# A change to a kernel

A Trainium2 kernel in raw Bass. Each change is traced through the code before it is run; then its result is given, and at the end why.

## The inputs

From the reference program:

~~~python
kernel_name = 'mk_seq_preln_d1_jaxref_r4_e393f2'
~~~

The reference program's inputs, by name, type and shape:

~~~text
L0_attn_x: float32 [32, 512, 256]
L0_attn_W_dq: float32 [64, 256]
L0_attn_W_uq: float32 [256, 64]
L0_attn_W_dkv: float32 [64, 256]
L0_attn_W_uk: float32 [256, 64]
L0_attn_W_uv: float32 [256, 64]
L0_attn_W_o: float32 [256, 256]
L0_ffn_weight: float32 [256, 256]
L0_ffn_aux_weight1: float32 [256, 256]
L0_ffn_aux_weight2: float32 [256, 256]
L0_ffn_bias: float32 [256]
~~~

## The kernel

This version passes the check below.

~~~python
from contextlib import ExitStack
import concourse.bass as bass
from concourse import mybir
F32 = mybir.dt.float32
BF16 = mybir.dt.bfloat16
ALU = mybir.AluOpType
ACT = mybir.ActivationFunctionType
P = 128
NH, HS = 16, 16
HQ = 4
NQ = NH // HQ
PARTS = 6
ROWS = PARTS * HS
Q_PART = (0, 0, 1, 1, 0, 2)
K_PART = (0, 1, 0, 1, 2, 0)
PAIRS = 5
UNITS = 9
HALF = P // 2
EPS = 1e-5
MASKED = -3.0e38
FILLS = (
    (0, 0, "A xT0"), (0, 1, "A xT1"), (0, 2, "A down"), (0, 3, "M 0"), (0, 3, "A qk0"), (0, 4, "A qk1"),
    (1, 0, "A qk2"), (1, 1, "A qk3"), (1, 3, "M 1"), (1, 3, "D y0"), (1, 4, "D y1"),
    (2, 0, "D y2"), (2, 1, "D y3"), (2, 2, "A v0"), (2, 3, "M 2"), (2, 4, "A v1"),
    (3, 1, "D xT0"), (3, 2, "D xT1"), (3, 3, "M 3"), (3, 3, "D f0"), (3, 4, "D f1"),
)
MID_SLOTS = [(0, 4), (1, 0), (1, 1), (1, 2)]
LOW_SLOTS = [(0, 4), (1, 0), (1, 1), (1, 2)]
Y_SLOTS = [f[:2] for f in FILLS if f[2][:3] == "D y"]
A_FILLS = [f[2] for f in FILLS if f[2][0] == "A"]
D_FILLS = [f[2] for f in FILLS if f[2][0] == "D"]
def block_kernel(nc, x, w_down, w_uq, w_uqT, w_uk, w_dq, w_uv, w_oT, w_1T, w_a1, w_a2, bias, out):
    NB, T, C = x.shape
    NT = T // P
    CT = C // P
    L = w_uk.shape[1]
    SCALE = float(HS) ** -0.5
    assert (NT, CT, L) == (4, 2, 64)
    def known(k):
        return isinstance(k, int)
    def fills(k):
        return [f[2] for f in FILLS if not (f[2][0] == "A" and known(k) and k == NB - 1)
                and not (f[2][0] == "D" and known(k) and k == 0)]
    def fill_no(k, name):
        if known(k) and k == -1:
            return A_FILLS.index(name)
        base = len(A_FILLS)
        if known(k) and k == 0:
            return base + fills(0).index(name)
        base += len(fills(0))
        if known(k) and k == NB:
            return base + len(FILLS) * (NB - 2) + len(fills(NB - 1)) + D_FILLS.index(name)
        return (k - 1) * len(FILLS) + base + fills(k).index(name)
    def wait(eng, sem, value):
        if not known(value) or value > 0:
            eng.wait_ge(sem, value)
    def wait_apart(eng, sem, value, passed):
        eng.wait_ge(sem, value)
        if not known(value):
            eng.sem_inc(passed, 1)
    with ExitStack() as ctx:
        def sb(name, shape, dt=F32):
            return ctx.enter_context(nc.sbuf_tensor(name, shape, dt))
        def pb(name, shape, dt=F32):
            return ctx.enter_context(nc.psum_tensor(name, shape, dt))
        def sem(name):
            return ctx.enter_context(nc.semaphore(name))
        wd = sb("wd", [P, CT, P])
        wuq = sb("wuq", [P, CT, L])
        wuk = sb("wuk", [P, CT, L])
        wdq = sb("wdq", [L, C])
        wuv = sb("wuv", [P, CT, L])
        woT = sb("woT", [P, CT, C])
        w1T = sb("w1T", [P, CT, C])
        wa1 = sb("wa1", [P, CT, C])
        wa2 = sb("wa2", [P, CT, C])
        gqk = sb("gqk", [L, L])
        m1T = sb("m1T", [P, CT, C])
        wf = sb("wf", [P, CT, C])
        wq = sb("wq", [P, C])
        wk = sb("wk", [P, C])
        wv = sb("wv", [P, C])
        bias_b = sb("bias_b", [P, 2, C])
        ident = sb("ident", [P, P])
        ident_b = sb("ident_b", [P, P], BF16)
        causal = sb("causal", [P, T])
        after = sb("after", [P, 2, P], BF16)
        half = sb("half", [P, NT])
        xin = sb("xin", [P, NT, C])
        xres = sb("xres", [P, NT, C])
        stats = sb("stats", [P, NT, 6])
        mv = sb("mv", [P, NT, 2])
        ve = sb("ve", [P, NT])
        rstd = sb("rstd", [P, NT])
        shift = sb("shift", [P, NT])
        nshift = sb("nshift", [P, NT])
        xn = sb("xn", [P, NT, C])
        xnT = sb("xnT", [P, CT, T])
        downT = sb("downT", [P, T])
        qk = [sb(f"qk{j}", [P, T]) for j in range(4)]
        qpart = [sb(f"qpart{i}", [P, T // HALF, 2, HALF], BF16) for i in range(3)]
        kpart = [sb(f"kpart{i}", [P, 2, T], BF16) for i in range(3)]
        rest = [[sb(f"{n}rest{g}", [P, T]) for g in range(2)] for n in "qk"]
        qs = [sb(f"qs{i}", [P, NH // 2, T // HALF, 2, HALF], BF16) for i in range(2)]
        ks = [sb(f"ks{i}", [P, NH, T], BF16) for i in range(2)]
        vv = [sb(f"vv{i}", [P, NT, NH, 32]) for i in range(2)]
        NM = HQ // 2 * (T // HALF)
        mx = sb("mx", [P, NQ, NM])
        scrap = sb("scrap", [P, 2, T], BF16)
        nm = sb("nm", [P, 2, 3, NM], BF16)
        nr = sb("nr", [P, 2, 2, NM])
        nmT = sb("nmT", [3 * NM, 2, P], BF16)
        probs = [sb(f"probs{u}", [P, 2, T]) for u in range(PAIRS)]
        yT = sb("yT", [P, NQ, T])
        rden = sb("rden", [P, 2, NH])
        yb = sb("yb", [P, NT, C])
        x1 = sb("x1", [P, NT, C])
        stats2 = sb("stats2", [P, NT, 6])
        mv2 = sb("mv2", [P, NT, 2])
        ve2 = sb("ve2", [P, NT])
        rstd2 = sb("rstd2", [P, NT])
        shift2 = sb("shift2", [P, NT])
        nshift2 = sb("nshift2", [P, NT])
        xn2 = sb("xn2", [P, NT, C])
        xn2T = sb("xn2T", [P, CT, T])
        hb = sb("hb", [P, 2, 2, C])
        xo = sb("xo", [P, 2, 2, C])
        st_ps = pb("st_ps", [P, 2, 2, T])
        s_ps = pb("s_ps", [P, 2, T])
        pv_ps = pb("pv_ps", [P, T])
        sh_ps = pb("sh_ps", [P, T])
        sh_bf = sh_ps[:].bitcast(BF16)
        w_in = sem("w_in")
        dve_passed = sem("dve_passed")
        pool_passed = sem("pool_passed")
        consts = sem("consts")
        tri0 = sem("tri0")
        prep_mm = sem("prep_mm")
        prep_out = sem("prep_out")
        x_in = sem("x_in")
        r_in = sem("r_in")
        stat1, mv1 = sem("stat1"), sem("mv1")
        pool1 = sem("pool1")
        xn_ok = sem("xn_ok")
        filled = sem("filled")
        emptied = sem("emptied")
        hi_ok = sem("hi_ok")
        rest_ok = sem("rest_ok")
        mid_ok = sem("mid_ok")
        low_ok = sem("low_ok")
        stacked = sem("stacked")
        s_full = sem("s_full")
        s_read = sem("s_read")
        neg = sem("neg")
        max_in = [sem(f"max_in{i}") for i in range(2)]
        st_full = sem("st_full")
        exp_ok = sem("exp_ok")
        pv_ok = sem("pv_ok")
        yT_ok = sem("yT_ok")
        rden_ok = sem("rden_ok")
        x1_ok = sem("x1_ok")
        stat2, mv2_ok = sem("stat2"), sem("mv2_ok")
        pool2 = sem("pool2")
        xn2_ok = sem("xn2_ok")
        th_ok = sem("th_ok")
        xo_ok = sem("xo_ok")
        xo_out = [sem(f"xo_out{i}") for i in range(2)]
        N_W = 12
        block = ctx.enter_context(nc.Block())
        def programme(eng, prelude, step, tail):
            prelude()
            step(-1, 3, 1)
            for s in range(4):
                step(0, s, 0)
            with eng.Fori(0, (NB - 4) // 2) as i:
                for odd in range(2):
                    for s in range(4):
                        step(i * 2 + 1 + odd, s, 1 - odd)
            for k in range(NB - 3, NB):
                for s in range(4):
                    step(k, s, k % 2)
            step(NB, 0, 0)
            tail()
        def has(k, s):
            if not known(k):
                return True, True, True
            n = 4 * k + s
            return 0 <= n - 1 < NQ * NB, 0 <= n < NQ * NB, 0 <= n + 1 < NQ * NB
        def has_pv(k, s):
            return not known(k) or 0 <= 4 * k + s - 2 < NQ * NB
        def has_batch(b):
            return not known(b) or 0 <= b < NB
        def jobs(k):
            if not known(k):
                return True, True
            return 0 <= k < NB - 1, 1 <= k < NB
        def step_fills(k, s, u):
            if known(k) and k in (-1, NB):
                return []
            return [f[2] for f in FILLS if f[:2] == (s, u) and f[2] in fills(k)]
        def part(which, i, g):
            return (qpart[i][:, :, g, :], kpart[i][:, g, :])[which]
        def as_part(which, v):
            return (v.rearrange("p (j q) -> p j q", q=HALF), v)[which]
        @block.sync
        def _(sp):
            def load_x(b):
                wait(sp, xn_ok, b)
                sp.dma_start(xin[:], x[b].rearrange("(t p) c -> p t c", p=P)).then_inc(x_in, 16)
            def load_res(b):
                sp.dma_start(xres[:], x[b].rearrange("(t p) c -> p t c", p=P)).then_inc(r_in, 16)
            def stack_parts(b, par, which):
                stack, order = ((qs, Q_PART), (ks, K_PART))[which]
                if which == 0:
                    wait(sp, st_full, (b - 1) * (PAIRS * NQ))
                for r, p in sorted(enumerate(order), key=lambda a: a[1]):
                    sp.wait_ge((hi_ok, mid_ok, low_ok)[p], b * 4 + 2 * (which + 1))
                    sp.dma_start(stack[par][HS * r:HS * (r + 1)], (qpart, kpart)[which][p][:])\
                        .then_inc(stacked, 16)
            def max_rows(k, s, par):
                sp.wait_ge(emptied, fill_no(k, f"M {s}") + 1)
                sp.dma_start(qs[par][ROWS:ROWS + 3, 2 * s:2 * (s + 1)], nmT[:, s % 2, :])\
                    .then_inc(max_in[s % 2], 16)
            def store(b, f):
                sp.wait_ge(xo_ok, b * 2 + (f + 1))
                sp.dma_start(out[b, 2 * f * P:2 * (f + 1) * P, :].rearrange("(t p) c -> p t c", p=P),
                             xo[:, f]).then_inc(xo_out[f], 16)
            def prelude():
                load_x(0)
                for dst, src in ((wd, w_down), (wuq, w_uq), (wuk, w_uk), (wuv, w_uv), (woT, w_oT),
                                 (w1T, w_1T), (wa1, w_a1), (wa2, w_a2)):
                    sp.dma_start(dst[:], src.rearrange("(t p) n -> p t n", p=P)).then_inc(w_in, 16)
                sp.dma_start(wdq[:], w_dq).then_inc(w_in, 16)
                for t in range(2):
                    sp.dma_start(bias_b[:, t, :], bias.partition_broadcast(P)).then_inc(w_in, 16)
                sp.wait_ge(consts, 1)
                sp.dma_start(wq[0:L, :], w_uqT).then_inc(w_in, 16)
                load_x(1)
                stack_parts(0, 0, 0)
                stack_parts(0, 0, 1)
            def step(k, s, par):
                _, mt, _ = has(k, s)
                a, d = jobs(k)
                if s == 0 and mt:
                    if has_batch(k + 2):
                        load_x(k + 2)
                    if d:
                        load_res(k - 1)
                if s == 1 and a:
                    stack_parts(k + 1, 1 - par, 0)
                if mt:
                    max_rows(k, s, par)
                if s == 1 and a:
                    stack_parts(k + 1, 1 - par, 1)
                if s == 3 and d:
                    store(k - 1, 0)
                    store(k - 1, 1)
            def tail():
                load_res(NB - 1)
                store(NB - 1, 0)
                store(NB - 1, 1)
                for f in range(2):
                    sp.wait_ge(xo_out[f], 16 + 16 * NB)
            programme(sp, prelude, step, tail)
        @block.gpsimd
        def _(pool):
            passed = pool_passed
            def prelude():
                for t in (wk, wv, wq, ident, ident_b, causal, after):
                    nc.gpsimd.memset(t[:], 0.0)
                for i in range(2):
                    for t in (qs[i], ks[i], vv[i]):
                        nc.gpsimd.memset(t[:], 0.0)
                nc.gpsimd.memset(half[:], -0.5).then_inc(tri0, 1)
                pool.wait_ge(tri0, 1)
                for i in range(2):
                    nc.gpsimd.memset(ks[i][ROWS:ROWS + 3, :, :], 1.0).then_inc(tri0, 1)
                    pool.wait_ge(tri0, i + 2)
                for i in range(2):
                    nc.gpsimd.memset(vv[i][:, :, :, HS:HS + 1], 1.0)
                for t in (ident, ident_b):
                    nc.gpsimd.affine_select(out=t[:], in_=t[:], compare_op=ALU.not_equal, fill=1.0, base=0,
                                            pattern=[[-1, P]], channel_multiplier=1)
                nc.gpsimd.affine_select(out=after[:], in_=after[:], compare_op=ALU.is_ge, fill=MASKED, base=0,
                                        pattern=[[0, 2], [1, P]], channel_multiplier=-1).then_inc(tri0, 1)
                for a in range(2):
                    tri = causal[HALF * a:HALF * (a + 1), T - HALF:T]
                    pool.wait_ge(tri0, 3 + a)
                    nc.gpsimd.affine_select(out=tri, in_=tri, compare_op=ALU.is_ge, fill=MASKED, base=0,
                                            pattern=[[-1, HALF]], channel_multiplier=1)\
                        .then_inc((tri0, consts)[a], 1)
                for f in range(2):
                    pool.sem_inc(xo_out[f], 16)
                norm1(0)
                for j in range(4):
                    low(0, j)
            def norm(b, src, into, mean_var, done, chain, ok, tmp):
                ve_, rstd_, shift_, nshift_ = tmp
                wait_apart(pool, done, b + 1, passed)
                nc.gpsimd.tensor_scalar(ve_[:], mean_var[:, :, 1], 1.0, EPS, ALU.mult, ALU.add)\
                    .then_inc(chain, 1)
                pool.wait_ge(chain, b * 4 + 1)
                nc.gpsimd.tensor_tensor(rstd_[:], ve_[:], half[:], ALU.pow).then_inc(chain, 1)
                pool.wait_ge(chain, b * 4 + 2)
                nc.gpsimd.tensor_tensor(shift_[:], mean_var[:, :, 0], rstd_[:], ALU.mult).then_inc(chain, 1)
                wait_apart(pool, chain, b * 4 + 3, passed)
                nc.gpsimd.tensor_scalar(nshift_[:], shift_[:], -1.0, 1.0, ALU.mult, ALU.mult)\
                    .then_inc(chain, 1)
                wait_apart(pool, chain, b * 4 + 4, passed)
                for t in range(NT):
                    last = nc.gpsimd.tensor_scalar(into[:, t, :], src[:, t, :], rstd_[:, t:t + 1],
                                                   nshift_[:, t:t + 1], ALU.mult, ALU.add)
                last.then_inc(ok, 1)
            def norm1(b):
                norm(b, xin, xn, mv, mv1, pool1, xn_ok, (ve, rstd, shift, nshift))
            def norm2(b):
                norm(b, x1, xn2, mv2, mv2_ok, pool2, xn2_ok, (ve2, rstd2, shift2, nshift2))
            def low(b, j):
                which, g = j // 2, j % 2
                pool.wait_ge(mid_ok, b * 4 + (j + 1))
                nc.gpsimd.tensor_tensor(part(which, 2, g), as_part(which, rest[which][g][:]), part(which, 1, g),
                                        ALU.subtract).then_inc(low_ok, 1)
            def negate(n, s):
                i = s % 2
                m = mx[:, s, :]
                wait_apart(pool, s_read, n * UNITS + UNITS, passed)
                nc.gpsimd.tensor_scalar(nm[:, i, 0], m, -1.0, 1.0, ALU.mult, ALU.mult).then_inc(neg, 1)
                pool.wait_ge(neg, n * 5 + 1)
                nc.gpsimd.tensor_tensor(nr[:, i, 0], m, nm[:, i, 0], ALU.add).then_inc(neg, 1)
                wait_apart(pool, neg, n * 5 + 2, passed)
                nc.gpsimd.tensor_scalar(nm[:, i, 1], nr[:, i, 0], -1.0, 1.0, ALU.mult, ALU.mult)\
                    .then_inc(neg, 1)
                pool.wait_ge(neg, n * 5 + 3)
                nc.gpsimd.tensor_tensor(nr[:, i, 1], nr[:, i, 0], nm[:, i, 1], ALU.add).then_inc(neg, 1)
                wait_apart(pool, neg, n * 5 + 4, passed)
                nc.gpsimd.tensor_scalar(nm[:, i, 2], nr[:, i, 1], -1.0, 1.0, ALU.mult, ALU.mult)\
                    .then_inc(neg, 1)
            def add_residual(k, t):
                b = k - 1
                pool.wait_ge(emptied, fill_no(k, f"D y{t}") + 1)
                if t == 0:
                    pool.wait_ge(r_in, b * 16 + 16)
                nc.gpsimd.tensor_tensor(x1[:, t, :], yb[:, t, :], xres[:, t, :], ALU.add)\
                    .then_inc(x1_ok, 1)
            def add_ffn(b, f):
                pool.wait_ge(th_ok, b * 2 + (f + 1))
                pool.wait_ge(xo_out[f], b * 16 + 16)
                nc.gpsimd.tensor_tensor(xo[:, f], x1[:, 2 * f:2 * f + 2, :], hb[:, f], ALU.add)\
                    .then_inc(xo_ok, 1)
            def step(k, s, par):
                st, mt, _ = has(k, s)
                a, d = jobs(k)
                n = k * 4 + s
                for u in range(PAIRS):
                    if u == 0 and mt:
                        negate(n, s)
                    if a and (s, u) in LOW_SLOTS:
                        low(k + 1, LOW_SLOTS.index((s, u)))
                    if d and (s, u) in Y_SLOTS:
                        add_residual(k, Y_SLOTS.index((s, u)))
                    if d and (s, u) == (2, 4):
                        norm2(k - 1)
                    if (s, u) == (3, 3) and has_batch(k + 2):
                        norm1(k + 2)
                    if d and (s, u) == (3, 4):
                        add_ffn(k - 1, 0)
                        add_ffn(k - 1, 1)
            def tail():
                for t in range(NT):
                    add_residual(NB, t)
                norm2(NB - 1)
                add_ffn(NB - 1, 0)
                add_ffn(NB - 1, 1)
            programme(pool, prelude, step, tail)
        @block.scalar
        def _(act):
            def copy_out(k, name, dst, src):
                act.wait_ge(filled, fill_no(k, name) + 1)
                nc.scalar.activation(dst, src, ACT.Copy).then_inc(emptied, 1)
            def mid(k, j):
                which, g = j // 2, j % 2
                act.wait_ge(rest_ok, k * 4 + (4 + j + 1))
                nc.scalar.activation(part(which, 1, g), as_part(which, rest[which][g][:]), ACT.Copy)\
                    .then_inc(mid_ok, 1)
            def values(k, f, par):
                copy_out(k, f"A v{f}", vv[par][:, 2 * f:2 * f + 2, :, 0:HS],
                         sh_ps[:].rearrange("p (t h d) -> p t h d", t=2, h=NH))
            def prelude():
                copy_out(-1, "A xT0", xnT[:, 0, :], sh_ps[:])
                copy_out(-1, "A xT1", xnT[:, 1, :], sh_ps[:])
                copy_out(-1, "A down", downT[:], sh_ps[:])
                for j in range(4):
                    copy_out(-1, f"A qk{j}", qk[j][:], sh_ps[:])
                    mid(-1, j)
                act.wait_ge(consts, 1)
                values(-1, 0, 0)
                values(-1, 1, 0)
            def exp(n, s, u):
                pair = (n - 1) * PAIRS + u
                act.wait_ge(st_full, pair + 1)
                wait(act, pv_ok, (n - 2) * 3 + (1, 1, 2, 2, 3)[u])
                nc.scalar.activation(probs[u][:], st_ps[:, (s + 1 + u) % 2, :, :], ACT.Exp, scale=SCALE)\
                    .then_inc(exp_ok, 1)
            def outputs(k, s, n):
                act.wait_ge(pv_ok, (n - 2) * 3 + 3)
                if s == 2 and jobs(k)[1]:
                    act.wait_ge(filled, fill_no(k, "D y3") + 1)
                nc.scalar.activation(yT[:, (s - 2) % NQ, :], pv_ps[:], ACT.Copy).then_inc(yT_ok, 1)
            def tanh(k, f):
                act.wait_ge(emptied, fill_no(k, f"D f{f}") + 1)
                nc.scalar.activation(hb[:, f], hb[:, f], ACT.Tanh).then_inc(th_ok, 1)
            def evacuate(k, name, s, par):
                i = int(name[-1]) if name[-1].isdigit() else 0
                if name[:3] == "A x":
                    copy_out(k, name, xnT[:, i, :], sh_ps[:])
                elif name == "A down":
                    copy_out(k, name, downT[:], sh_ps[:])
                elif name[:3] == "A q":
                    copy_out(k, name, qk[i][:], sh_ps[:])
                elif name[:3] == "A v":
                    values(k, i, 1 - par)
                elif name[0] == "M":
                    copy_out(k, name, nmT[:, s % 2, :], sh_bf[0:3 * NM, 0:P])
                elif name[:3] == "D x":
                    copy_out(k, name, xn2T[:, i, :], sh_ps[:])
            def step(k, s, par):
                st, _, _ = has(k, s)
                a, d = jobs(k)
                n = k * 4 + s
                for u in range(PAIRS):
                    if st:
                        exp(n, s, u)
                    if u == 2 and has_pv(k, s):
                        outputs(k, s, n)
                    for name in step_fills(k, s, u):
                        evacuate(k, name, s, par)
                    if a and (s, u) in MID_SLOTS:
                        mid(k, MID_SLOTS.index((s, u)))
                    if d and (s, u) == (3, 4):
                        tanh(k, 0)
                        tanh(k, 1)
            def tail():
                outputs(NB, 1, 4 * NB + 1)
                copy_out(NB, "D xT0", xn2T[:, 0, :], sh_ps[:])
                copy_out(NB, "D xT1", xn2T[:, 1, :], sh_ps[:])
                tanh(NB, 0)
                tanh(NB, 1)
            programme(act, prelude, step, tail)
        @block.vector
        def _(dve):
            passed = dve_passed
            def prep(i, dst, src):
                dve.wait_ge(prep_mm, i + 1)
                nc.vector.tensor_copy(dst, src).then_inc(prep_out, 1)
            def statistics(src, tiles, st_, done):
                for t in tiles:
                    last = nc.vector.bn_stats(st_[:, t, :], src[:, t, :])
                if tiles[-1] == NT - 1:
                    last.then_inc(done, 1)
            def aggregate(b, st_, done, mean_var, ok):
                wait_apart(dve, done, b + 1, passed)
                for t in range(NT):
                    last = nc.vector.bn_aggr(mean_var[:, t, :], st_[:, t, :])
                last.then_inc(ok, 1)
            def stats1(b):
                dve.wait_ge(x_in, b * 16 + 16)
                wait(dve, xn_ok, b)
                statistics(xin, range(NT), stats, stat1)
            def split(k, j):
                which, g = j // 2, j % 2
                dve.wait_ge(emptied, fill_no(k, f"A qk{j}") + 1)
                if j == 0:
                    wait(dve, stacked, (k + 1) * (16 * 2 * PARTS))
                nc.vector.tensor_copy(part(which, 0, g), as_part(which, qk[j][:])).then_inc(hi_ok, 1)
                dve.wait_ge(hi_ok, k * 4 + (4 + j + 1))
                nc.vector.tensor_tensor(as_part(which, rest[which][g][:]), as_part(which, qk[j][:]),
                                        part(which, 0, g), ALU.subtract).then_inc(rest_ok, 1)
            def unit(n, s, i):
                wait_apart(dve, s_full, n * UNITS + (i + 1), passed)
                bank = (s + i) % 2
                for pair, j, at in unit_parts(i):
                    w = HALF * (j + 1)
                    last = nc.vector.tensor_tensor_reduce(
                        scrap[:, bank, at:at + w], s_ps[:, bank, at:at + w], causal[:, T - w:T], 1.0, MASKED,
                        ALU.add, ALU.max, mx[:, s, T // HALF * pair + j:T // HALF * pair + j + 1])
                last.then_inc(s_read, 1)
            def normalise(k, t):
                b = k - 1
                y = sh_ps[:].rearrange("p (h e) -> p h e", h=NH)
                dve.wait_ge(filled, fill_no(k, f"D y{t}") + 1)
                nc.vector.reciprocal(rden[:, t % 2, :], y[:, :, HS]).then_inc(rden_ok, 1)
                dve.wait_ge(rden_ok, b * NT + (t + 1))
                nc.vector.tensor_tensor(yb[:, t, :].rearrange("p (h d) -> p h d", h=NH), y[:, :, 0:HS],
                                        rden[:, t % 2, :].unsqueeze(2).to_broadcast([P, NH, HS]), ALU.mult)\
                    .then_inc(emptied, 1)
            def stats2_(b, tiles):
                dve.wait_ge(x1_ok, b * NT + (tiles[-1] + 1))
                statistics(x1, tiles, stats2, stat2)
            def add_bias(k, f):
                dve.wait_ge(filled, fill_no(k, f"D f{f}") + 1)
                nc.vector.tensor_tensor(hb[:, f], sh_ps[:].rearrange("p (t c) -> p t c", t=2), bias_b[:],
                                        ALU.add).then_inc(emptied, 1)
            def prelude():
                dve.wait_ge(consts, 1)
                prep(0, gqk[:], st_ps[0:L, 0, 0, 0:L])
                prep(1, wk[L:P, :], st_ps[L:P, 0, 1, 0:C])
                prep(2, wv[L:P, :], st_ps[L:P, 1, 0, 0:C])
                prep(3, m1T[:], st_ps[:, 1, 1, :].rearrange("p (t c) -> p t c", t=CT))
                prep(4, wf[:], s_ps[:, 0, :].rearrange("p (t c) -> p t c", t=CT))
                stats1(0)
                aggregate(0, stats, stat1, mv, mv1)
                for j in range(4):
                    split(-1, j)
            def step(k, s, par):
                _, _, ss = has(k, s)
                a, d = jobs(k)
                for u in range(PAIRS):
                    if ss:
                        for i in range(2 * u, min(2 * u + 2, UNITS)):
                            unit(k * 4 + (s + 1), (s + 1) % NQ, i)
                    for name in step_fills(k, s, u):
                        i = int(name[-1]) if name[-1].isdigit() else 0
                        if name[:3] == "A q":
                            split(k, i)
                        elif name[:3] == "D y":
                            normalise(k, i)
                        elif name[:3] == "D f":
                            add_bias(k, i)
                    if d and (s, u) == (2, 2):
                        stats2_(k - 1, [0, 1])
                    if d and (s, u) == (2, 3):
                        stats2_(k - 1, [2, 3])
                        aggregate(k - 1, stats2, stat2, mv2, mv2_ok)
                    if (s, u) == (3, 1) and has_batch(k + 2):
                        stats1(k + 2)
                    if (s, u) == (3, 2) and has_batch(k + 2):
                        aggregate(k + 2, stats, stat1, mv, mv1)
            def tail():
                for t in range(NT):
                    normalise(NB, t)
                stats2_(NB - 1, range(NT))
                aggregate(NB - 1, stats2, stat2, mv2, mv2_ok)
                add_bias(NB, 0)
                add_bias(NB, 1)
            programme(dve, prelude, step, tail)
        @block.tensor
        def _(pe):
            mm = nc.tensor.matmul
            def prelude():
                pe.wait_ge(w_in, 16 * N_W)
                pe.wait_ge(consts, 1)
                for c in range(CT):
                    last = mm(st_ps[0:L, 0, 0, 0:L], wuq[:, c, :], wuk[:, c, :], start=c == 0, stop=c == CT - 1)
                last.then_inc(prep_mm, 1)
                pe.wait_ge(prep_out, 1)
                mm(st_ps[L:P, 0, 1, 0:C], gqk[:], wdq[:], start=True, stop=True).then_inc(prep_mm, 1)
                for c in range(CT):
                    last = mm(st_ps[L:P, 1, 0, 0:C], wuv[:, c, :], woT[:, c, :], start=c == 0, stop=c == CT - 1)
                last.then_inc(prep_mm, 1)
                for m in range(CT):
                    for c in range(CT):
                        last = mm(st_ps[:, 1, 1, C * m:C * (m + 1)], wa1[:, c, P * m:P * (m + 1)], w1T[:, c, :],
                                  start=c == 0, stop=c == CT - 1)
                last.then_inc(prep_mm, 1)
                pe.wait_ge(prep_out, 4)
                for m in range(CT):
                    for c in range(CT):
                        last = mm(s_ps[:, 0, C * m:C * (m + 1)], m1T[:, c, P * m:P * (m + 1)], wa2[:, c, :],
                                  start=c == 0, stop=c == CT - 1)
                last.then_inc(prep_mm, 1)
                pe.wait_ge(prep_out, 5)
                for name in A_FILLS:
                    fill(-1, name, 0)
            def fill(k, name, s):
                wait(pe, emptied, fill_no(k, name))
                kind, i = name[:-1], int(name[-1]) if name[-1].isdigit() else 0
                if name[:3] == "A x":
                    if i == 0:
                        pe.wait_ge(xn_ok, k + 2)
                    for t in range(NT):
                        last = nc.tensor.transpose(sh_ps[:, P * t:P * (t + 1)], xn[:, t, P * i:P * (i + 1)],
                                                   ident[:])
                elif name == "A down":
                    for c in range(CT):
                        last = mm(sh_ps[:], wd[:, c, :], xnT[:, c, :], start=c == 0, stop=c == CT - 1)
                elif name[:3] == "A q":
                    w, g = (wq, wk)[i // 2], i % 2
                    last = mm(sh_ps[:], w[:, P * g:P * (g + 1)], downT[:], start=True, stop=True)
                elif name[:3] == "A v":
                    for t in range(2):
                        at = P * (2 * i + t)
                        last = mm(sh_ps[:, C * t:C * (t + 1)], downT[:, at:at + P], wv[:], start=True, stop=True)
                elif name[:1] == "M":
                    pe.wait_ge(neg, (k * 4 + s) * 5 + 5)
                    last = nc.tensor.transpose(sh_bf[0:3 * NM, 0:P],
                                               nm[:, s % 2].rearrange("p i m -> p (i m)"), ident_b[:])
                elif name[:3] == "D y":
                    pe.wait_ge(yT_ok, k * 4)
                    for q in range(NQ):
                        last = nc.tensor.transpose(sh_ps[:, P * q:P * (q + 1)], yT[:, q, P * i:P * (i + 1)],
                                                   ident[:])
                elif name[:3] == "D x":
                    if i == 0:
                        pe.wait_ge(xn2_ok, k)
                    for t in range(NT):
                        last = nc.tensor.transpose(sh_ps[:, P * t:P * (t + 1)], xn2[:, t, P * i:P * (i + 1)],
                                                   ident[:])
                else:
                    for t in range(2):
                        at = P * (2 * i + t)
                        for c in range(CT):
                            last = mm(sh_ps[:, C * t:C * (t + 1)], xn2T[:, c, at:at + P], wf[:, c, :],
                                      start=c == 0, stop=c == CT - 1)
                last.then_inc(filled, 1)
            def transposed_scores(k, s, u, par):
                q, sp_, pair = (s - 1) % NQ, (1 - par if s == 0 else par), (k * 4 + (s - 1)) * PAIRS + u
                if u == 0:
                    pe.wait_ge(max_in[(s - 1) % 2], k * 32 + (16 * (s // 2 + 1) if s % 2 else 16 * (s // 2)))
                wait(pe, exp_ok, pair - 1)
                for bank in range(2):
                    to = st_ps[:, (s + 1 + u) % 2, bank, :]
                    at_diagonal, masks = {0: (to[:, 0:P], 1), 1: (to[:, 0:2 * P], 2), 2: (
                        to.rearrange("p (x y) -> p x y", x=2)[:, :, 0:P], 2)}[u // 2]
                    mm(at_diagonal, ident_b[:], after[:, 0:masks, :], start=True, stop=False,
                       skip_group_check=True)
                    for b_, at, hh, j in pair_parts(u):
                        if b_ == bank:
                            h = HQ * q + hh
                            last = mm(to[:, at:at + T - P * j].rearrange("p (x y) -> p x y", y=HALF),
                                      ks[sp_][:, h, P * j:P * (j + 1)], qs[sp_][:, h // 2, 2 * j:, h % 2, :],
                                      start=False, stop=True, skip_group_check=True)
                last.then_inc(st_full, 1)
            def scores(k, s, i, par):
                q, sp_, n = (s + 1) % NQ, (1 - par if s == NQ - 1 else par), k * 4 + (s + 1)
                if q == 0 and i == 0:
                    pe.wait_ge(stacked, (k + 2) * (16 * 2 * PARTS))
                wait(pe, s_read, n * UNITS + (i - 1))
                for pair, j, at in unit_parts(i):
                    w = HALF * (j + 1)
                    for a in range(2):
                        last = mm(s_ps[HALF * a:HALF * (a + 1), (q + i) % 2, at:at + w],
                                  qs[sp_][0:ROWS, HQ // 2 * q + pair, j, a, :],
                                  ks[sp_][0:ROWS, HQ * q + 2 * pair + a, 0:w], start=True, stop=True)
                last.then_inc(s_full, 1)
            def outputs(k, s, lag, tiles, par):
                q, vp, n = (s - lag) % NQ, (1 - par if s < lag else par), k * 4 + (s - lag)
                u = {0: 1, 1: 3, 2: 4}[tiles[0]]
                pe.wait_ge(exp_ok, n * PAIRS + (u + 1))
                if tiles[0] == 0:
                    wait(pe, yT_ok, n)
                for j in tiles:
                    for hh in range(HQ):
                        u, bank, at = next((u, b_, a_) for u in range(PAIRS) for b_, a_, h_, j_ in pair_parts(u)
                                           if (h_, j_) == (hh, j))
                        last = mm(pv_ps[32 * hh:32 * (hh + 1), P * j:T], vv[vp][:, j, HQ * q + hh, :],
                                  probs[u][:, bank, at:at + T - P * j], start=j == 0, stop=j == 2,
                                  skip_group_check=True)
                last.then_inc(pv_ok, 1)
            def step(k, s, par):
                st, _, ss = has(k, s)
                for u in range(PAIRS):
                    if st:
                        transposed_scores(k, s, u, par)
                    if ss:
                        scores(k, s, 2 * u, par)
                    for name in step_fills(k, s, u):
                        if name[0] == "M":
                            fill(k, name, s)
                    if u == 0 and has_pv(k, s):
                        outputs(k, s, 2, [1, 3], par)
                    if u == 1 and has_pv(k, s):
                        outputs(k, s, 2, [2], par)
                    if u == 3 and st:
                        outputs(k, s, 1, [0], par)
                    if ss and 2 * u + 1 < UNITS:
                        scores(k, s, 2 * u + 1, par)
                    for name in step_fills(k, s, u):
                        if name[0] != "M":
                            fill(k, name, s)
            def tail():
                outputs(NB, 1, 2, [1, 3], 0)
                outputs(NB, 1, 2, [2], 0)
                for name in D_FILLS:
                    fill(NB, name, 0)
            programme(pe, prelude, step, tail)
def pair_parts(u):
    if u < 2:
        return [(b, 0, 2 * u + b, 0) for b in range(2)]
    if u < 4:
        return [(b, at, 2 * (u - 2) + b, j) for b in range(2) for at, j in ((0, 3), (P, 1))]
    return [(b, 2 * P * i, 2 * b + i, 2) for b in range(2) for i in range(2)]
def unit_parts(i):
    if i == 8:
        return [(0, 3, 0), (1, 3, 4 * HALF)]
    pair, i = divmod(i, 4)
    return [(pair, 7 - i, 0)] + ([(pair, i - 1, (8 - i) * HALF)] if i else [])
def kernel(L0_attn_x, L0_attn_W_dq, L0_attn_W_uq, L0_attn_W_dkv, L0_attn_W_uk, L0_attn_W_uv, L0_attn_W_o,
           L0_ffn_weight, L0_ffn_aux_weight1, L0_ffn_aux_weight2, L0_ffn_bias):
    import numpy as np
    import concourse.bacc as bacc
    from concourse.bass_utils import run_bass_kernel_spmd
    x, w_dq, w_uq, w_dkv, w_uk, w_uv, w_o, w1, a1, a2, bias = (np.asarray(a) for a in (
        L0_attn_x, L0_attn_W_dq, L0_attn_W_uq, L0_attn_W_dkv, L0_attn_W_uk, L0_attn_W_uv, L0_attn_W_o,
        L0_ffn_weight, L0_ffn_aux_weight1, L0_ffn_aux_weight2, L0_ffn_bias))
    lat, c = w_dq.shape
    def spread(w):
        return np.ascontiguousarray(w.reshape(lat, 8, 2, HS).transpose(0, 2, 3, 1).reshape(lat, c))
    arrays = {
        "x": x, "w_down": np.concatenate([w_dq, w_dkv]).T, "w_uq": w_uq, "w_uqT": spread(w_uq.T), "w_uk": w_uk,
        "w_dq": spread(w_dq), "w_uv": w_uv, "w_oT": w_o.T, "w_1T": w1.T, "w_a1": a1, "w_a2": a2, "bias": bias,
    }
    arrays = {name: np.ascontiguousarray(a) for name, a in arrays.items()}
    nc = bacc.Bacc("TRN2", target_bir_lowering=False, num_devices=1)
    args = [nc.dram_tensor(name, a.shape, mybir.dt.from_np(a.dtype), kind="ExternalInput").ap()
            for name, a in arrays.items()]
    out = nc.dram_tensor("out", x.shape, F32, kind="ExternalOutput").ap()
    block_kernel(nc, *args, out)
    r = run_bass_kernel_spmd(nc, [arrays], core_ids=[0])
    return r.results[0]["out"]
~~~

## The check

Each version is built for the chip and then run in the instruction-level simulator with its race detector on. The run must end, and the outputs must be finite and agree with the reference within bounds. A version can fail by a data race, a semaphore race, a deadlock, NaN or inf, wrong values, a read of memory that it has not written, or a refusal by the build. The simulator fills memory that was never written with NaN and refuses most reads of bytes that still belong to an earlier tile.

## Change 1, to the kernel above

~~~diff
--- before.py
+++ after.py
@@ -11,6 +11,7 @@
 NQ = NH // HQ
 PARTS = 6
 ROWS = PARTS * HS
+K_ST = ROWS + 3
 Q_PART = (0, 0, 1, 1, 0, 2)
 K_PART = (0, 1, 0, 1, 2, 0)
 PAIRS = 5
@@ -20,12 +21,13 @@
 MASKED = -3.0e38
 FILLS = (
     (0, 0, "A xT0"), (0, 1, "A xT1"), (0, 2, "A down"), (0, 3, "M 0"), (0, 3, "A qk0"), (0, 4, "A qk1"),
-    (1, 0, "A qk2"), (1, 1, "A qk3"), (1, 3, "M 1"), (1, 3, "D y0"), (1, 4, "D y1"),
-    (2, 0, "D y2"), (2, 1, "D y3"), (2, 2, "A v0"), (2, 3, "M 2"), (2, 4, "A v1"),
-    (3, 1, "D xT0"), (3, 2, "D xT1"), (3, 3, "M 3"), (3, 3, "D f0"), (3, 4, "D f1"),
+    (1, 0, "A qk2"), (1, 1, "A qk3"), (1, 2, "D y0"), (1, 3, "M 1"), (1, 3, "D y1"), (1, 4, "D y2"),
+    (2, 0, "D y3"), (2, 1, "A v0"), (2, 2, "A v1"), (2, 3, "M 2"),
+    (3, 0, "D xT0"), (3, 1, "D xT1"), (3, 2, "D f0"), (3, 3, "M 3"), (3, 4, "D f1"),
 )
-MID_SLOTS = [(0, 4), (1, 0), (1, 1), (1, 2)]
-LOW_SLOTS = [(0, 4), (1, 0), (1, 1), (1, 2)]
+SPLIT_SLOTS = [(0, 4), (1, 0), (1, 1), (1, 2)]
+MID_SLOTS = [(1, 0), (1, 1), (1, 2), (1, 3)]
+LOW_SLOTS = [(1, 0), (1, 1), (1, 2), (1, 3)]
 Y_SLOTS = [f[:2] for f in FILLS if f[2][:3] == "D y"]
 A_FILLS = [f[2] for f in FILLS if f[2][0] == "A"]
 D_FILLS = [f[2] for f in FILLS if f[2][0] == "D"]
@@ -85,6 +87,7 @@
         ident_b = sb("ident_b", [P, P], BF16)
         causal = sb("causal", [P, T])
         after = sb("after", [P, 2, P], BF16)
+        ones = sb("ones", [ROWS, NH * T * 3 // ROWS], BF16)
         half = sb("half", [P, NT])
         xin = sb("xin", [P, NT, C])
         xres = sb("xres", [P, NT, C])
@@ -133,8 +136,11 @@
         w_in = sem("w_in")
         dve_passed = sem("dve_passed")
         pool_passed = sem("pool_passed")
+        pe_passed = sem("pe_passed")
         consts = sem("consts")
         tri0 = sem("tri0")
+        padded = sem("padded")
+        ones_in = sem("ones_in")
         prep_mm = sem("prep_mm")
         prep_out = sem("prep_out")
         x_in = sem("x_in")
@@ -235,6 +241,9 @@
                     sp.dma_start(bias_b[:, t, :], bias.partition_broadcast(P)).then_inc(w_in, 16)
                 sp.wait_ge(consts, 1)
                 sp.dma_start(wq[0:L, :], w_uqT).then_inc(w_in, 16)
+                sp.wait_ge(padded, 1)
+                for i in range(2):
+                    sp.dma_start(ks[i][ROWS:K_ST], ones[:]).then_inc(ones_in, 16)
                 load_x(1)
                 stack_parts(0, 0, 0)
                 stack_parts(0, 0, 1)
@@ -268,16 +277,8 @@
             def prelude():
                 for t in (wk, wv, wq, ident, ident_b, causal, after):
                     nc.gpsimd.memset(t[:], 0.0)
-                for i in range(2):
-                    for t in (qs[i], ks[i], vv[i]):
-                        nc.gpsimd.memset(t[:], 0.0)
                 nc.gpsimd.memset(half[:], -0.5).then_inc(tri0, 1)
                 pool.wait_ge(tri0, 1)
-                for i in range(2):
-                    nc.gpsimd.memset(ks[i][ROWS:ROWS + 3, :, :], 1.0).then_inc(tri0, 1)
-                    pool.wait_ge(tri0, i + 2)
-                for i in range(2):
-                    nc.gpsimd.memset(vv[i][:, :, :, HS:HS + 1], 1.0)
                 for t in (ident, ident_b):
                     nc.gpsimd.affine_select(out=t[:], in_=t[:], compare_op=ALU.not_equal, fill=1.0, base=0,
                                             pattern=[[-1, P]], channel_multiplier=1)
@@ -285,13 +286,13 @@
                                         pattern=[[0, 2], [1, P]], channel_multiplier=-1).then_inc(tri0, 1)
                 for a in range(2):
                     tri = causal[HALF * a:HALF * (a + 1), T - HALF:T]
-                    pool.wait_ge(tri0, 3 + a)
+                    pool.wait_ge(tri0, 2 + a)
                     nc.gpsimd.affine_select(out=tri, in_=tri, compare_op=ALU.is_ge, fill=MASKED, base=0,
                                             pattern=[[-1, HALF]], channel_multiplier=1)\
                         .then_inc((tri0, consts)[a], 1)
+                norm1(0)
                 for f in range(2):
                     pool.sem_inc(xo_out[f], 16)
-                norm1(0)
                 for j in range(4):
                     low(0, j)
             def norm(b, src, into, mean_var, done, chain, ok, tmp):
@@ -358,7 +359,7 @@
                         low(k + 1, LOW_SLOTS.index((s, u)))
                     if d and (s, u) in Y_SLOTS:
                         add_residual(k, Y_SLOTS.index((s, u)))
-                    if d and (s, u) == (2, 4):
+                    if d and (s, u) == (2, 2):
                         norm2(k - 1)
                     if (s, u) == (3, 3) and has_batch(k + 2):
                         norm1(k + 2)
@@ -391,8 +392,9 @@
                 copy_out(-1, "A down", downT[:], sh_ps[:])
                 for j in range(4):
                     copy_out(-1, f"A qk{j}", qk[j][:], sh_ps[:])
+                for j in range(4):
                     mid(-1, j)
-                act.wait_ge(consts, 1)
+                act.wait_ge(padded, 1)
                 values(-1, 0, 0)
                 values(-1, 1, 0)
             def exp(n, s, u):
@@ -430,14 +432,15 @@
                 for u in range(PAIRS):
                     if st:
                         exp(n, s, u)
-                    if u == 2 and has_pv(k, s):
+                    if u == 1 and has_pv(k, s):
                         outputs(k, s, n)
                     for name in step_fills(k, s, u):
                         evacuate(k, name, s, par)
                     if a and (s, u) in MID_SLOTS:
                         mid(k, MID_SLOTS.index((s, u)))
+                    if d and (s, u) == (3, 3):
+                        tanh(k, 0)
                     if d and (s, u) == (3, 4):
-                        tanh(k, 0)
                         tanh(k, 1)
             def tail():
                 outputs(NB, 1, 4 * NB + 1)
@@ -501,6 +504,10 @@
                 nc.vector.tensor_tensor(hb[:, f], sh_ps[:].rearrange("p (t c) -> p t c", t=2), bias_b[:],
                                         ALU.add).then_inc(emptied, 1)
             def prelude():
+                for i in range(2):
+                    nc.vector.memset(vv[i][:, :, :, HS:HS + 1], 1.0)
+                    nc.vector.memset(vv[i][:, :, :, HS + 1:], 0.0)
+                nc.vector.memset(ones[:], 1.0).then_inc(padded, 1)
                 dve.wait_ge(consts, 1)
                 prep(0, gqk[:], st_ps[0:L, 0, 0, 0:L])
                 prep(1, wk[L:P, :], st_ps[L:P, 0, 1, 0:C])
@@ -518,17 +525,17 @@
                     if ss:
                         for i in range(2 * u, min(2 * u + 2, UNITS)):
                             unit(k * 4 + (s + 1), (s + 1) % NQ, i)
+                    if a and (s, u) in SPLIT_SLOTS:
+                        split(k, SPLIT_SLOTS.index((s, u)))
                     for name in step_fills(k, s, u):
                         i = int(name[-1]) if name[-1].isdigit() else 0
-                        if name[:3] == "A q":
-                            split(k, i)
-                        elif name[:3] == "D y":
+                        if name[:3] == "D y":
                             normalise(k, i)
                         elif name[:3] == "D f":
                             add_bias(k, i)
-                    if d and (s, u) == (2, 2):
+                    if d and (s, u) == (2, 0):
                         stats2_(k - 1, [0, 1])
-                    if d and (s, u) == (2, 3):
+                    if d and (s, u) == (2, 1):
                         stats2_(k - 1, [2, 3])
                         aggregate(k - 1, stats2, stat2, mv2, mv2_ok)
                     if (s, u) == (3, 1) and has_batch(k + 2):
@@ -569,6 +576,7 @@
                                   start=c == 0, stop=c == CT - 1)
                 last.then_inc(prep_mm, 1)
                 pe.wait_ge(prep_out, 5)
+                pe.wait_ge(ones_in, 32)
                 for name in A_FILLS:
                     fill(-1, name, 0)
             def fill(k, name, s):
@@ -591,7 +599,7 @@
                         at = P * (2 * i + t)
                         last = mm(sh_ps[:, C * t:C * (t + 1)], downT[:, at:at + P], wv[:], start=True, stop=True)
                 elif name[:1] == "M":
-                    pe.wait_ge(neg, (k * 4 + s) * 5 + 5)
+                    wait_apart(pe, neg, (k * 4 + s) * 5 + 5, pe_passed)
                     last = nc.tensor.transpose(sh_bf[0:3 * NM, 0:P],
                                                nm[:, s % 2].rearrange("p i m -> p (i m)"), ident_b[:])
                 elif name[:3] == "D y":
@@ -627,7 +635,7 @@
                         if b_ == bank:
                             h = HQ * q + hh
                             last = mm(to[:, at:at + T - P * j].rearrange("p (x y) -> p x y", y=HALF),
-                                      ks[sp_][:, h, P * j:P * (j + 1)], qs[sp_][:, h // 2, 2 * j:, h % 2, :],
+                                      ks[sp_][0:K_ST, h, P * j:P * (j + 1)], qs[sp_][0:K_ST, h // 2, 2 * j:, h % 2, :],
                                       start=False, stop=True, skip_group_check=True)
                 last.then_inc(st_full, 1)
             def scores(k, s, i, par):
~~~

### Trace

1. The diff, hunk by hunk.
 - `K_ST = 99`.
 - FILLS reordered: `D y0..y3` at (1,2),(1,3),(1,4),(2,0); `A v0/v1` at (2,1),(2,2); `D xT0/xT1/f0` at (3,0),(3,1),(3,2). SPLIT_SLOTS is new; MID and LOW slots move one later.
 - Buffer `ones` [96,256] BF16; semaphores `pe_passed`, `padded`, `ones_in`.
 - SP writes ks rows 96..98 from `ones`.
 - Pool loses the memsets of qs, ks, vv; `tri0` counts shift; `norm1(0)` precedes the `xo_out` increments; `norm2` moves to (2,2).
 - ACT: prelude mids come after all four copies; the wait becomes `padded`; `outputs` moves to u=1; `tanh(k,0)` to (3,3).
 - DVE: memsets vv columns 16..31 and `ones`; splits go by SPLIT_SLOTS; stats2 moves to (2,0),(2,1).
 - PE: waits `ones_in` 32; `wait_apart` on neg; transposed scores contract over 99 rows.

2. Fill numbering. The new list has 6+6+4+5 = 21 entries, the same set. PE emits M before other fills in a slot, and the list puts `M 1` before `D y1` at (1,3). A_FILLS and D_FILLS keep their orders. Hence `fill_no` matches emission for k=0 (13 entries, no D), a middle k (21) and NB-1 (12). Each fill waits on `emptied` for all earlier ones, so increments by ACT and DVE to `emptied` stay strictly serial.

3. Are any bytes of qs, ks now read unwritten? Scores read rows 0:96. The six stack DMAs write 16 rows each: 16·1024 elements per row group, equal to 128·1024/8·... To be exact, qpart holds 128·1024 = 131072 elements and the target 16·8·8·2·64 = 131072. All 96 rows are covered, guarded by `stacked` (k+2)*192. Transposed scores read 0:99; qs rows 96..98 for heads of q come from `max_rows`, 3·2·1024 = 6144 = 48·128, guarded by `max_in`. Rows 99..127 are no longer named by any operand.

4. ks rows 96..98: 3·16·512 = 24576 elements, and `ones` has 96·256 = 24576, both BF16. The differing shapes resemble the nmT-to-qs DMA already used, equal in count. SP waits `padded` 1; the two DMAs raise `ones_in` by 16 each, and PE waits 32, the full sum, before any fill and so before any score. The Trainium skill's DMA page says a partial count tells nothing of landed bytes; 32 is the full count of both. No stack write touches these rows later.

5. vv: DVE writes column 16 and columns 17..31 in both buffers, ACT `values` writes 0..15 for all four tiles. The increment sits on the later `ones` memset; VectorE is a strict FIFO and starts the next instruction once the pipe empties, so the earlier memsets are covered. ACT waits `padded`; PE waits `prep_out`, raised by DVE after them. For vv[1] the values arrive during k=0 at (2,1),(2,2), before batch 1 outputs. A 4-D memset with free dims 4,16,15 is within three free dims.

6. Pool prelude counts: `half` raises tri0 to 1, `after` to 2, the a=0 select waits 2 and raises to 3, the a=1 select waits 3 and raises `consts`. Removed waits (tri0 2 and 3) belonged to the removed ks memsets. The causal select still follows its memset through tri0 1. `xo_out` is incremented before `add_ffn(0)` on the same queue, and the first store needs `xo_ok` after that.

7. Splits. Copy `A qk0` is at ACT (0,3) and split 0 at DVE (0,4); `A qk3` at (1,1), split 3 at (1,2); each waits on `emptied`. Could an ACT copy overwrite qk[j] while the previous split reads it? ACT passed `mid` of the previous batch, which waits `rest_ok`, so no. Parts 0..2 are protected by `stacked` at j=0. For k=NB-1 `a` is false, so splits, mids and lows vanish together. In the prelude the four copies use four buffers; mids wait rest_ok 1..4.

8. Does any cycle appear at step 1? DVE (1,2) split 3 waits ACT `A qk3` at (1,1), which follows ACT `outputs` needing PE `outputs [2]` at (1,1). PE gets there after scores i=2, which needs s_read for unit 1, done at DVE (1,0). PE `A qk3` follows scores i=3, needing unit 2... the wait is `i - 1` = 2 reads, units 0 and 1, also done. PE `outputs [2]` needs exp pair u=4 of an earlier step. No cycle. SP stacks Q after low 1 at Pool (1,1), then `max_rows(k,1)` after `M 1` at (1,3), then K after low 3; none needs step 2.

9. `D y0` at PE (1,2) waits yT_ok 4k. ACT `outputs` for n-2 = 4k-1 runs at (1,1), so it is met. yT[:,0] is overwritten at ACT (2,1), after waiting `filled` of `D y3`, which PE issues at (2,0) and whose predecessor `D y2` DVE empties at (1,4). pv_ps reuse still waits yT_ok n at u=3. The tail calls `outputs(NB,1)` on both sides.

10. Normalisation chain: normalise y3 at DVE (2,0) precedes stats2 [0,1] there; Pool adds y3 at (2,0) after `negate`, whose units ran a step earlier. stats2 [2,3] at (2,1) waits x1_ok; norm2 at (2,2) waits mv2; `D xT0` at (3,0) waits xn2_ok k. xn2 reuse: Pool has waited on later `emptied` counts. hb[:,0] is rewritten at DVE (3,2) after x1_ok, raised by Pool after the prior add_ffn.

11. `A v0` overwrites vv[1-par] at (2,1); batch k-1 reads end at PE (1,1), and the fill is issued after. `tanh(k,0)` waits on `emptied` f0, raised by DVE (3,2), before `M 3` needs it. M fills stay at u=3, so the nm and nmT protections are unchanged.

12. Space in bytes per partition: constants 24592, batch inputs through rest 47296, qs and ks 65536, vv 16384, mx to nmT 3264, probs 20480, yT 8192, rden 128, the remainder 24768. That is 210640, plus 512 for `ones`: 211152 against about 212,800; rounding nine 16-byte tensors to 32 adds 144. It fits. Three more semaphores make about 42 of the 256 on the core, of which some are reserved. `pe.sem_inc` uses the call that DVE and Pool use, with no waiter on it.

13. Weighing. No step left an open fault. The riskiest new access is the 99-row read of ks and qs without zero fill, closed by `pe.wait_ge(ones_in, 32)`, `stacked` and `max_in`. The forecast is that the version will pass.

Verdict before the run: it passes the check (chance of passing: 88 in 100).

### Result

The version passed the check.

## Why change 1 passed

A near version failed with a data race:

~~~text
RaceCondition: Serialization hazard (Pool instruction with Q7 core 6 writing SBUF partitions 96-111 then Pool instruction with Q7 core 0 writing SBUF partitions 96-111): the earlier instruction is Pool instruction #26 and engine Pool is only synchronized with Pool instructions through #22 when the current instruction issues; two Q7 cores both reading, or both writing, the same 16 SBUF partitions at the same time can corrupt data and hang the Pool engine (seen on trn2 hardware). Make the Pool engine wait for the earlier instruction's completion before it issues the current one.
Earlier instruction:
[cut]
~~~

From that version to this one (the hunks that bear on the fault; one other is left out):

~~~diff
--- before.py
+++ after.py
@@ -88,4 +88,5 @@
         causal = sb("causal", [P, T])
         after = sb("after", [P, 2, P], BF16)
+        ones = sb("ones", [ROWS, NH * T * 3 // ROWS], BF16)
         half = sb("half", [P, NT])
         xin = sb("xin", [P, NT, C])
@@ -136,6 +137,9 @@
         dve_passed = sem("dve_passed")
         pool_passed = sem("pool_passed")
+        pe_passed = sem("pe_passed")
         consts = sem("consts")
         tri0 = sem("tri0")
+        padded = sem("padded")
+        ones_in = sem("ones_in")
         prep_mm = sem("prep_mm")
         prep_out = sem("prep_out")
@@ -238,4 +242,7 @@
                 sp.wait_ge(consts, 1)
                 sp.dma_start(wq[0:L, :], w_uqT).then_inc(w_in, 16)
+                sp.wait_ge(padded, 1)
+                for i in range(2):
+                    sp.dma_start(ks[i][ROWS:K_ST], ones[:]).then_inc(ones_in, 16)
                 load_x(1)
                 stack_parts(0, 0, 0)
@@ -285,12 +292,4 @@
                         .then_inc((tri0, consts)[a], 1)
                 norm1(0)
-                for i in range(2):
-                    pool.wait_ge(consts, i + 1)
-                    nc.gpsimd.memset(ks[i][ROWS:K_ST, :, :], 1.0).then_inc(consts, 1)
-                    nc.gpsimd.memset(vv[i][:, :, :, HS + 1:], 0.0)
-                pool.wait_ge(consts, 3)
-                for i in range(2):
-                    last = nc.gpsimd.memset(vv[i][:, :, :, HS:HS + 1], 1.0)
-                last.then_inc(consts, 1)
                 for f in range(2):
                     pool.sem_inc(xo_out[f], 16)
@@ -396,5 +395,5 @@
                 for j in range(4):
                     mid(-1, j)
-                act.wait_ge(consts, 4)
+                act.wait_ge(padded, 1)
                 values(-1, 0, 0)
                 values(-1, 1, 0)
@@ -506,4 +505,8 @@
                                         ALU.add).then_inc(emptied, 1)
             def prelude():
+                for i in range(2):
+                    nc.vector.memset(vv[i][:, :, :, HS:HS + 1], 1.0)
+                    nc.vector.memset(vv[i][:, :, :, HS + 1:], 0.0)
+                nc.vector.memset(ones[:], 1.0).then_inc(padded, 1)
                 dve.wait_ge(consts, 1)
                 prep(0, gqk[:], st_ps[0:L, 0, 0, 0:L])
@@ -574,4 +577,5 @@
                 last.then_inc(prep_mm, 1)
                 pe.wait_ge(prep_out, 5)
+                pe.wait_ge(ones_in, 32)
                 for name in A_FILLS:
                     fill(-1, name, 0)
~~~

The place most likely to break is the filling of `ks` rows 96 to 98. The settled rule counts a Pool instruction's Q7 cores from its operand's start partition, so `memset(ks[i][ROWS:K_ST, :, :], 1.0)` puts core 0 on partition 96, while an instruction starting at 0 puts core 6 there. The message states that two cores writing the same 16 partitions need a wait between them.

In the near version those memsets came directly after `norm1(0)`, and `pool.wait_ge(consts, i + 1)` with i=0 waits only for the second causal select, which is older than the norm. The message's #26 is likely the last of the four `tensor_scalar` writes of `xn`: Pool was synchronized through #22, and #23 to #26 fits the four instructions after the last wait in `norm`. The message does not print the later instruction's text.

The change takes these writes off Pool. DVE fills `ones` and the `vv` columns, `sp.dma_start(ks[i][ROWS:K_ST], ones[:])` writes the rows, and `pe.wait_ge(ones_in, 32)` orders the reads.

In the first kernel, `pool.wait_ge(tri0, 1)` and `pool.wait_ge(tri0, i + 2)` protected the same memsets. The one remaining Pool operand starting off 0, the second causal half at 64, waits for `tri0` 3; `norm1` follows it through `consts` and `mv1`.

On a chip. No chip run of this version is shown, and a pass in the simulator leaves that open.

The trace in hindsight. The forecast was right; steps 3 to 5 closed the new data path. No step examined Q7 cores sharing partitions; step 6 only noted that the removed waits belonged to the removed `ks` memsets, so the real hazard went unnamed.

Step 3: "16·1024 elements per row group" is false: it is 16·8192 = 131072, as its next sentence has it.

Step 5: "starts the next instruction once the pipe empties" is false as a rule: the Trainium skill's VectorE page says an instruction that is not held starts earlier, and the `ones` memset, starting in the same quadrant, is not held.

Step 8: scores i=2 "needs s_read for unit 1" is false: the value is n·9+1, unit 0 alone.

The pass settles, for the simulator, the differing DMA shapes, and shows that the tensors fit; it does not check the total 211152 itself.

To carry over. When a Pool instruction whose operand starts off partition 0 is moved or added, check that a wait covers the Pool instruction just before it that touches the same 16 partitions through another core; a wait on an older semaphore value does not.
